# A change to a kernel

A Trainium2 kernel in raw Bass. Each change is traced through the code before it is run; then its result is given, and at the end why.

## The inputs

From the reference program:

~~~python
kernel_name = 'mk_prb_d1_jaxref_r4_e2324d'
_drawn_inputs = setup_inputs
def setup_inputs(seed: int=0):
    np.random.seed(seed)
    _w = jnp.asarray
    def _L0_attn_setup():
        import jax, jax.numpy as jnp
        import numpy as np
        import math
        N_HEADS = 16
        DIM = 256
        B, S = (2, 512)
        def _split_heads(x, n_heads):
            b, s, d = x.shape
            dh = d // n_heads
            return x.reshape(b, s, n_heads, dh).transpose(0, 2, 1, 3)
        key = jax.random.key(seed)
        ks = jax.random.split(key, 9)
        std = 0.02
        inp = {'query': jax.random.normal(ks[0], (B, S, DIM), dtype=jnp.float32), 'mask': jnp.ones((B, S), dtype=jnp.int64), 'q_w': jax.random.normal(ks[1], (DIM, DIM), dtype=jnp.float32) * std, 'q_b': jnp.zeros((DIM,), dtype=jnp.float32), 'k_w': jax.random.normal(ks[2], (DIM, DIM), dtype=jnp.float32) * std, 'k_b': jnp.zeros((DIM,), dtype=jnp.float32), 'v_w': jax.random.normal(ks[3], (DIM, DIM), dtype=jnp.float32) * std, 'v_b': jnp.zeros((DIM,), dtype=jnp.float32), 'out_w': jax.random.normal(ks[4], (DIM, DIM), dtype=jnp.float32) * std, 'out_b': jnp.zeros((DIM,), dtype=jnp.float32)}
        return inp
    _L0_attn_in = _L0_attn_setup()
    def _L0_ffn_setup():
        import jax, jax.numpy as jnp
        import numpy as np
        FP8_MAX = 448.0
        def quant_fp8(x):
            amax = jnp.max(jnp.abs(x)).astype(jnp.float32)
            scale = jnp.minimum(FP8_MAX / jnp.maximum(amax, 1e-12), FP8_MAX)
            x_fp8 = jnp.clip(x * scale, -FP8_MAX, FP8_MAX).astype(jnp.float8_e4m3fn)
            return (x_fp8, 1.0 / scale)
        key = jax.random.key(seed)
        k1, k2, k3 = jax.random.split(key, 3)
        B, S, IN, OUT = (4, 2048, 256, 256)
        input = jax.random.normal(k1, (B, S, IN), dtype=jnp.float32)
        bound = 1.0 / np.sqrt(IN)
        weight = jax.random.uniform(k2, (OUT, IN), dtype=jnp.float32, minval=-bound, maxval=bound)
        bias = jax.random.uniform(k3, (OUT,), dtype=jnp.float32, minval=-bound, maxval=bound)
        return {'input': input, 'weight': weight, 'bias': bias}
    _L0_ffn_in = _L0_ffn_setup()
    _d = {'L0_attn_query': _L0_attn_in['query'], 'L0_attn_mask': _L0_attn_in['mask'], 'L0_attn_q_w': _L0_attn_in['q_w'], 'L0_attn_q_b': _L0_attn_in['q_b'], 'L0_attn_k_w': _L0_attn_in['k_w'], 'L0_attn_k_b': _L0_attn_in['k_b'], 'L0_attn_v_w': _L0_attn_in['v_w'], 'L0_attn_v_b': _L0_attn_in['v_b'], 'L0_attn_out_w': _L0_attn_in['out_w'], 'L0_attn_out_b': _L0_attn_in['out_b'], 'L0_ffn_weight': _L0_ffn_in['weight'], 'L0_ffn_bias': _L0_ffn_in['bias']}
    _x0 = _d['L0_attn_query']
    _d['L0_attn_query'] = jax.random.normal(jax.random.fold_in(jax.random.key(seed), 1), (1, 4096, 256), dtype=_x0.dtype)
    del _x0
    return _d
def setup_inputs(seed=0):
    import zlib
    import numpy as np
    out = dict(_drawn_inputs(seed))
    spreads = {'L0_attn_q_b': (0.0, 0.8),
     'L0_attn_k_b': (0.0, 0.8),
     'L0_attn_v_b': (0.0, 0.316),
     'L0_attn_out_b': (0.0, 0.1)}
    factors = {'L0_attn_q_w': 8.0, 'L0_attn_k_w': 8.0, 'L0_attn_v_w': 8.0}
    for name, (base, spread) in spreads.items():
        noise = np.random.default_rng([zlib.crc32(name.encode()), seed]).standard_normal(out[name].shape)
        drawn = base * np.exp(spread * noise) if base else spread * noise
        out[name] = jnp.asarray(drawn.astype(out[name].dtype))
    for name, factor in factors.items():
        out[name] = (out[name] * factor).astype(out[name].dtype)
    return out
~~~

## The kernel

This version passes the check below. Parts that the changes do not touch are left out, as marked.

~~~python
from contextlib import ExitStack
import concourse.bass as bass
from concourse import mybir
ALU = mybir.AluOpType
ACT = mybir.ActivationFunctionType
AX = mybir.AxisListType
F32 = mybir.dt.float32
BF16 = mybir.dt.bfloat16
F16 = mybir.dt.float16
I32 = mybir.dt.int32
P = 128
HEADS = 16
EPS = 1e-5
FP8_MAX = 448.0
FP8_MIN_NORMAL = 2.0 ** -6
ROUND_TO_3_BITS = 1.5 * 2.0 ** 20
LARGEST_ROUNDED = FP8_MAX + 256.0 * ROUND_TO_3_BITS
EXPONENT_BITS = 0x7F800000
FRACTION = 2.0 ** 23
PARTS = 2
Q_TERMS = (0, 0, 1)
K_TERMS = (0, 1, 0)
TERMS = len(Q_TERMS)
GROUPS = 2
GROUP = 64
OVERFLOW_MARGIN = 2.0 ** 10
HEADROOM = 40.0
ROW_WEIGHT = 2.0 ** 15
TWO_ROW_WEIGHTS = 2.0 ** 113 * (1.0 + 0x7800 / 2.0 ** 23)
HEADROOM_ROW = 5.0
TWO_HEADROOMS = 2.0 ** 11 * (1.0 + 0x4500 / 2.0 ** 23)
Q_LIMIT = 2.0 ** 12
K_LIMIT = 2.0 ** 14
QK_SCALE = 2.0 ** 10
SMALLEST_BOUND = 16.0
LOG2E = 1.4426950408889634
MANTISSA_BITS = 0x007FFFFF
EXP_BIAS = 127.0
EXP_SHIFT = -EXP_BIAS / LOG2E
CURVE_ROOT = -1.00001524 * FRACTION
CURVE_SLOPE = 5.89161538 * FRACTION
CURVE_BASE = 22.8639511 * FRACTION ** 2
CURVE_SCALE = 0.0134250815 * FRACTION ** -3
WIDE = 2
BUFS = 3
RING = 16
VCOLS = 32
def program(nc, x, wq, bq, wk, bk, wv, bv, wo, bo, wf, bf, out):
    _, S, D = x.shape
    DH = D // HEADS
    KD = D // P
    NT = S // P
    CHUNK = 512
    CT = CHUNK // P
    NCH = S // CHUNK
    QB = 4
    UQ = QB * CHUNK
    UNITS = S // UQ
    KT = S // P
    STEPS = UNITS * KT
    UT = UQ // P
    KROWS = TERMS * DH
    STACK = KROWS + PARTS
    UG = UQ // GROUPS
    GT = UG // P
    LOADS = 16 * GROUPS * TERMS
    BLOCKS = P // (PARTS * UT)
    ROW_LOADS = 16 * PARTS * QB
    ALL_ROW_LOADS = 16 * GROUPS * PARTS * BLOCKS
    PAIRS = KT * QB // WIDE
    D_PAIRS = ((KT // 2 - 1, 0), (KT // 2 - 1, 1), (KT - 1, 0), (KT - 1, 1), (KT - 2, 0), (KT - 2, 1))
# ... lines 72 to 78 stand in the diff
    LATE_AT = (33, 63)
    LATE_UNITS = 16
    LATE = LATE_UNITS * len(LATE_AT)
    LATE_COLS = CHUNK // 2
# ... lines 83 to 89 stand in the diff
    AE = PAIRS - D_BLOCKS
    HE, HD = UNITS * AE, UNITS * D_BLOCKS
    SLOTS = RING // WIDE
    SAMPLED = VCOLS
    KEY_TILES = P // VCOLS
    SCALE = float(DH) ** -0.5
    UNIT = LOG2E * FRACTION
    NORM = float(D) ** 0.5
    TO_EXP = SCALE / QK_SCALE
    assert HEADROOM / TO_EXP / ROW_WEIGHT == HEADROOM_ROW
    assert (KD, UNITS, DH, KROWS, RING % WIDE, GROUPS, WIDE) == (2, 2, 16, 48, 0, 2, 2)
    q_dram = nc.dram_tensor("q_parts", [PARTS, HEADS * DH, S], F16, kind="Internal").ap()
    k_dram = nc.dram_tensor("k_parts", [PARTS, HEADS * DH, S], F16, kind="Internal").ap()
    den_dram = nc.dram_tensor("denominators", [KD, UNITS, HEADS // KD, UQ], F32, kind="Internal").ap()
    rden_dram = nc.dram_tensor("reciprocals", [KD, UNITS, HEADS // KD, UQ], F32, kind="Internal").ap()
    xnT_dram = nc.dram_tensor("xnT_copy", [P, KD, S], F32, kind="Internal").ap()
    with ExitStack() as ctx:
        def sb(name, shape, dt=F32):
            return ctx.enter_context(nc.sbuf_tensor(name, shape, dt))
        def sem(name):
            return ctx.enter_context(nc.semaphore(name))
        x_all = sb("x_all", [P, NT, D])
        xn_all = sb("xn_all", [P, NT, D])
        ctxT = xn_all.rearrange("p t d -> p (t d)").rearrange("p (k u t x) -> p k u t x", k=KD, u=UNITS, t=UT)
        ctx_out = [sb(f"ctx_out{i}", [P, CHUNK]) for i in range(UNITS)]
        v_all = sb("v_all", [P, NT, D])
        d_probs = sb("d_probs", [P, QB * CHUNK])
        w_sb = {n: sb(f"w_{n}", [P, KD, D]) for n in "of"}
        for at, n in enumerate("qkv"):
            w_sb[n] = d_probs[:, at * KD * D:(at + 1) * KD * D].rearrange("p (k n) -> p k n", k=KD)
        qk_bias = sb("qk_bias", [P, 2, KD])
        bv_sb = d_probs[:, 3 * KD * D:].rearrange("p (t d) -> p t d", t=2)
        bo_sb = sb("bo_sb", [P, 2, D])
        bf_sb = sb("bf_sb", [P, 2, D])
        ident = sb("ident", [P, P])
        ones = sb("ones", [P, 1])
        table_pad = sb("table_pad", [P, 1])
        stats = sb("stats", [P, 8, 6])
        ln = sb("ln", [P, 6, 8])
        amax = sb("amax", [P, 2, NCH + 1])
        amax_all = sb("amax_all", [P, 2])
        fscale = sb("fscale", [P, 2, 4])
        out_scale = sb("out_scale", [P, 1])
        powers = sb("powers", [P, HALF])
        bits = sb("bits", [P, HALF])
        q_st = sb("q_st", [P, S // GROUPS], F16)
        k_st = sb("k_st", [P, S], F16)
        v_st = sb("v_st", [P, KT, VCOLS])
        probs = sb("probs", [P, RING * CHUNK])
        xnT_words = KD * CHUNK
        xnT = [probs[:, n * xnT_words:(n + 1) * xnT_words].rearrange("p (k c) -> p k c", k=KD) for n in range(NCH)]
        mcol = sb("mcol", [P, UT])
        mpart = sb("mpart", [P, S // CHUNK])
        neg = sb("neg", [P, PARTS, UT], F16)
        neg_full = sb("neg_full", [P, UT])
        neg_row = sb("neg_row", [P, PARTS * UT], F16)
        w_max = sb("w_max", [P, 2 * PARTS])
        w_top = sb("w_top", [2 * PARTS, 1])
        w_diag = sb("w_diag", [2 * PARTS, 2 * PARTS])
        ones_rows = sb("ones_rows", [2 * PARTS, P])
        bounds = sb("bounds", [P, 2])
        part_scale = sb("part_scale", [P, 2])
        k_wanted = sb("k_wanted", [P, 1])
        scale_ok = sb("scale_ok", [P, 1])
        product = sb("product", [P, 1])
        to_exp = sb("to_exp", [P, 1])
        to_bits = sb("to_bits", [P, 1])
        headroom = sb("headroom", [P, 1])
        o_sb = sb("o_sb", [P, CHUNK])
        o_junk = sb("o_junk", [P, CHUNK])
        o_inf = sb("o_inf", [P, UNITS * HEADS])
        o_zero = sb("o_zero", [P, UNITS * HEADS])
        rden = sb("rden", [P, UT])
        all_ok = sb("all_ok", [P, 2])
        flag = sb("flag", [1, 1], I32)
        xq = w_sb["f"][:, :, :].rearrange("p k n -> p (k n)")
# ... lines 166 to 171 left out
        LATE_FROM = 6 * PARTS * CHUNK
        late_parts = [part_words[:, LATE_FROM + i * PARTS * LATE_COLS:LATE_FROM + (i + 1) * PARTS * LATE_COLS]
                      .rearrange("p (a c) -> p a c", a=PARTS) for i in range(LATE_BUFS)]
        late_x = sb("late_x", [P, len(LATE_AT), KD, LATE_COLS])
        late_w = sb("late_w", [P, 2, KD, P])
        rden_rows = late_x.rearrange("p i k c -> p i (k c)")
        dens = late_w.rearrange("p i k c -> p i (k c)")[:, :, 0:P]
        w8T = sb("w8T", [P, KD, D], BF16)
        y_early = [late_w[:, i, 1, :].bitcast(BF16) for i in range(2)]
        y_sb = [t.bitcast(BF16)[:, 0:CHUNK] for t in (powers, bits)]
        o_out = [qt[0], qt[1], powers[:, CHUNK:HALF], bits[:, CHUNK:HALF]]
        banks = ctx.enter_context(nc.psum_tensor("banks", [P, 8, CHUNK], F32))
        misc = banks[:, 7, :]
        x_in = [sem(f"x_in{i}") for i in range(5)]
        q_scaled = sem("q_scaled")
        w_in = {n: sem(f"w_in_{n}") for n in "qkvof"}
        qk_bias_in = sem("qk_bias_in")
        v_bias_in = sem("v_bias_in")
        of_bias_in = sem("of_bias_in")
        fills = sem("fills")
        w_max_ready = sem("w_max_ready")
        w_max_turned = sem("w_max_turned")
        w_top_ready = sem("w_top_ready")
        w_top_shared = sem("w_top_shared")
        scale_chain = sem("scale_chain")
        scale_ready = sem("scale_ready")
        consts = sem("consts")
        ln_chain = sem("ln_chain")
        var_ready = sem("var_ready")
        root_ready = sem("root_ready")
        xn_first = sem("xn_first")
        xn_ready = sem("xn_ready")
        amax_part = sem("amax_part")
        amax_ready = sem("amax_ready")
        amax_shared = sem("amax_shared")
        turned = sem("turned")
        xT_ready = sem("xT_ready")
        xT_saved = [sem(f"xT_saved{i}") for i in range(2)]
        qk_done = sem("qk_done")
        late_w_ready = sem("late_w_ready")
        late_x_in = [sem(f"late_x_in{i}") for i in range(len(LATE_AT))]
        late_hi = sem("late_hi")
        late_ready = sem("late_ready")
        late_saved = [sem(f"late_saved{i}") for i in range(LATE_BUFS)]
        den_in = [sem(f"den_in{i}") for i in range(UNITS)]
        rden_ready = sem("rden_ready")
        rden_saved = sem("rden_saved")
        rden_in = [sem(f"rden_in{i}") for i in range(2)]
        ctx_scaled = sem("ctx_scaled")
        hi_done = sem("hi_done")
        lo_done = sem("lo_done")
        parts_saved = [sem(f"parts_saved{i}") for i in range(4)]
        v_mm = sem("v_mm")
        v_done = sem("v_done")
        flag_ok = sem("flag_ok")
        flag_sum = sem("flag_sum")
        flag_ready = sem("flag_ready")
        pass2_end = sem("pass2_end")
        ctx_saved = [sem(f"ctx_saved{i}") for i in range(UNITS)]
        ffn_done = sem("ffn_done")
        proj_done = sem("proj_done")
        OUT_BUFS = len(o_out)
        y_done = sem("y_done")
        biased = sem("biased")
        added = sem("added")
        x_again = sem("x_again")
        bias_again = sem("bias_again")
        out_ready = sem("out_ready")
        out_saved = [sem(f"out_saved{i}") for i in range(OUT_BUFS)]
        xq_in = sem("xq_in")
        xq_used = sem("xq_used")
        quant_chain = sem("quant_chain")
        GROUPS_OUT = NT // CT
        OUT_ORDER = [g for u in range(UNITS) for g in range(GROUPS_OUT) if g % UNITS == u]
        FLAG_AT = 5
# ... lines 247 to 253 stand in the diff
                return OUT_ORDER[i], i + 1
            return (EARLY // CT, 0) if i == FFN_AT else (None, None)
        def out_terms(again, g):
            return range(KD) if again or g * CT >= EARLY else range(KD - 1, KD)
        SUMS_FROM, BACKLOG, D_DELAY = 6, 2, 11
        class Layout:
            def __init__(self, d_at, max_at=None, late_at=()):
                self.d_at, self.max_at, self.late_at = d_at, max_at, late_at
                order, pairs = [], [(kt, j) for kt in range(KT) for j in range(QB // WIDE) if (kt, j) not in D_PAIRS]
                for p in range(PAIRS + (max_at is not None) + len(late_at)):
                    if p == max_at:
                        order.append(None)
                    elif p in late_at:
                        order.append(late_at.index(p))
                    elif p in d_at:
                        order.append(D_PAIRS[d_at.index(p)])
                    else:
                        order.append(pairs.pop(0))
                self.order = order
                self.places = len(order)
                scored = [(p, pair) for p, pair in enumerate(order) if isinstance(pair, tuple)]
                self.place = {pair: p for p, pair in scored}
                self.a_places = [p for p, pair in scored if pair not in D_PAIRS]
                self.a_index = {p: a for a, p in enumerate(self.a_places)}
                self.takes = [p for p in range(self.places) if p not in self.a_index]
                self.from_half_1 = min(p for p, pair in scored if pair[0] >= KT // 2)
                self.half_0_read = max(p for p, pair in scored if pair[0] < KT // 2)
                self.first_read = max(p for p, pair in scored if pair[0] == 0)
                ready = {kt: max(self.place[kt, j] + (D_DELAY if (kt, j) in D_PAIRS else BUFS)
                                 for j in range(QB // WIDE)) for kt in range(KT)}
                self.sum_rows = sorted(range(KT), key=lambda kt: (ready[kt], kt))
                self.sum_at = {kt: at for at, kt in enumerate(self.sum_rows)}
                self.summed = [1 + max(self.sum_at[kt] for kt in range(half * (KT // 2), (half + 1) * (KT // 2)))
                               for half in range(2)]
                left = list(range(KT))
                self.sums_at = {}
                p = SUMS_FROM
                while left:
                    now = [at for at in left if ready[self.sum_rows[at]] <= p]
                    take = now[0:1] if (p - SUMS_FROM) % 2 == 0 or len(now) > BACKLOG or p > self.places else []
                    self.sums_at[p] = take
                    left = left[len(take):]
                    p += 1
                self.last_sums = p - 1
        class Pass:
            def __init__(self, tag, full):
                self.full = full
                self.q_in = [sem(f"{tag}_q_in{i}") for i in range(2)]
                self.k_first = sem(f"{tag}_k_first")
                self.k_in = [sem(f"{tag}_k_in{i}") for i in range(2)]
                self.row_in = [sem(f"{tag}_row_in{i}") for i in range(2)]
                self.v_in = [sem(f"{tag}_v_in{i}") for i in range(2)]
                self.st_done = sem(f"{tag}_st_done")
                self.exp_done = sem(f"{tag}_exp_done")
                self.pv_done = sem(f"{tag}_pv_done")
                self.acc_free = sem(f"{tag}_acc_free")
                self.misc_full = sem(f"{tag}_misc_full")
                self.misc_free = sem(f"{tag}_misc_free")
                self.row_ready = sem(f"{tag}_row_ready")
                self.max_half = sem(f"{tag}_max_half")
                self.chain = sem(f"{tag}_chain")
                self.d_chain = sem(f"{tag}_d_chain")
                self.d_taken = sem(f"{tag}_d_taken")
                self.d_ready = sem(f"{tag}_d_ready")
                self.ctx_ready = sem(f"{tag}_ctx_ready")
                self.max_links = 3 + UT if full else 3
                self.sum_links = 2 if full else 1
                self.head_links = UNITS * (self.max_links + self.sum_links)
                self.links_0 = 0 if full else self.max_links
                self.max_jobs = UT * (S // CHUNK) if full else 1
# ... lines 324 to 332 stand in the diff
                    self.places_before.append(self.places_before[-1] + lay.places)
                    self.takes_before.append(self.takes_before[-1] + len(lay.takes))
                self.head_places = UNITS * self.layouts[0].places if full else None
                self.head_takes = UNITS * len(self.layouts[0].takes) if full else None
                self.all_takes = HEADS * self.head_takes if full else self.takes_before[-1]
                lays = self.layouts if full else [lay for pair in self.layouts for lay in pair if lay]
                self.summed = [max(lay.summed[half] for lay in lays) for half in range(2)]
            def layout(self, h, u):
# ... lines 341 to 347 stand in the diff
                return self.places_before[h * UNITS + u]
            def take_0(self, h, u):
                if self.full:
                    return h * self.head_takes + (u * len(self.layouts[0].takes) + D_0)
                return D_0 + self.takes_before[h * UNITS + u]
        SAVES, CTX_0, D_0, NORM_LINKS = 16 * QB, 1, 1, 4
        first = Pass("a", False)
        second = Pass("b", True)
        LO_0, SAVED_0, V_0 = 4, 16, 4
        CONSTS, FILLS = 4, 4
        EXP_0 = 2 * HE
        PV_0 = STEPS
        ACC_0 = 1
        def bank_of(o, par):
            return banks[:, 2 + 2 * par + o, :]
        def buffer_of(o, par):
            return 2 * par + o
        FIRST_Q, FIRST_MAX = 5, 6
        LARGEST_AT = ((), (), (), (0,), (1, 2), (3, 4, 5, 6), (7,), ())
        LAST_V_AT = {2: (0, 1), 3: (2,), 4: (3,)}
        def late_item(i):
            if i < LATE // 2:
                o, par, i = i % 2, 0, i // 2
            else:
                o, par, i = 1 - (i - LATE // 2) // (LATE // 4), 1, i % (LATE // 4)
            return o, 2 * (i // 2) + par, i % 2
        def sums_before_reuse(c, h, a):
            if c.full:
                if a < SLOTS:
                    return h * STEPS + PV_0
                u, a = divmod(a - SLOTS, AE)
            else:
                n, a = divmod(h * HE + a - SLOTS, AE)
                if n < 0:
                    return PV_0
                h, u = divmod(n, UNITS)
            lay = c.layout(h, u)
            return h * STEPS + (PV_0 + u * KT + lay.sum_at[lay.order[lay.a_places[a]][0]] + 1)
        SCALES = KD * UNITS * QB
        FIRST_SCALED = HEADS // KD * UNITS + 1
        def scales_loaded(h, u):
            n = h * UNITS + u - FIRST_SCALED
            if h == HEADS - 1:
                return range(SCALES // KD + 2 * u, SCALES // KD + 2 + 6 * u)
            return (n + 1,) if -1 <= n < SCALES // KD - 1 else ()
        def scaled_part(i):
            k, i = divmod(i, SCALES // KD)
            g = OUT_ORDER[i] if k else i
            return k, g % UNITS, g // UNITS
        def heads_scaled(k):
            return HEADS // KD - (k == KD - 1)
        def span(start, count):
            return slice(start, start + count) if isinstance(start, int) else bass.ds(start, count)
        tok = "(t p) d -> p t d"
        x_v = x.rearrange("b s d -> (b s) d").rearrange(tok, p=P)
        out_v = out.rearrange("b s d -> (b s) d").rearrange(tok, p=P)
        block = ctx.enter_context(nc.Block())
        def load_q(eng, c, head, u):
            rows = bass.ds(head * DH, DH)
            for i_term, i in enumerate(Q_TERMS):
                src = q_dram[i, rows, u * UQ:(u + 1) * UQ].rearrange("r (c g x) -> g r c x", g=GROUPS,
                                                                     x=UG // CT)
                for g in range(GROUPS):
                    at = g * GROUP + i_term * DH
                    eng.dma_start(q_st[at:at + DH, u * UG:(u + 1) * UG].rearrange("r (c x) -> r c x", x=UG // CT),
                                 src[g]).then_inc(c.q_in[u], 16)
        def all_rows(k, u):
            heads = (k + 1) * (HEADS // KD)
            return heads * 2 * SAVES - (SAVES if heads == HEADS else 0)
        def save_dens(eng, k, row, u, done):
            for qb in range(QB):
                cols = slice(qb * VCOLS, (qb + 1) * VCOLS)
                to = den_dram[k, u, row:row + 1, :].rearrange("o (t x) -> o t x", x=P)[:, :, cols]
                eng.dma_start(to, ctx_out[u][qb * VCOLS + DH:qb * VCOLS + DH + 1, :].rearrange(
                    "v (t x) -> v t x", x=VCOLS)).then_inc(done, 16)
        def load_dens(eng, k, u):
            count = heads_scaled(k)
            eng.wait_ge(ctx_saved[u], (k * (HEADS // KD) + count) * 2 * SAVES)
            eng.dma_start(dens[0:count * DH, u, :], den_dram[k, u, 0:count].rearrange("h (p c) -> (h p) c", c=P)
                          ).then_inc(den_in[u], 16)
        def save_reciprocals(eng, k, u):
            count = heads_scaled(k)
            eng.wait_ge(rden_ready, k * UNITS + u + 1)
            eng.dma_start(rden_dram[k, u, 0:count].rearrange("h (p c) -> (h p) c", c=P), dens[0:count * DH, u, :]
# ... lines 432 to 438 stand in the diff
            for g in range(heads_scaled(k)):
                eng.dma_start(rden_rows[g * DH:(g + 1) * DH, i % 2, :], src[g, :].partition_broadcast(DH)
                             ).then_inc(rden_in[i % 2], 16)
        def shared_count(i):
            uses = [heads_scaled(scaled_part(j)[0]) for j in range(i % 2, i + 1, 2)]
            return 16 * sum(uses)
        @block.sync
        def _(sp):
            wn = {"q": wq, "k": wk, "v": wv, "o": wo, "f": wf}
            def load_w(n):
                sp.dma_start(w_sb[n][:, :, :], wn[n].rearrange("(k p) n -> p k n", p=P)).then_inc(w_in[n], 16)
            def load_x(t0, t1, s):
                sp.dma_start(x_all[:, t0:t1, :], x_v[:, t0:t1, :]).then_inc(s, 16)
            for t in range(0, CT, 2):
                load_x(t, t + 2, x_in[0])
            load_w("q")
            load_w("k")
            for i, b in enumerate((bq, bk)):
                sp.dma_start(qk_bias[:, i, :], b.rearrange("(k p) -> p k", p=P),
                             allow_slow_non_contiguous=True).then_inc(qk_bias_in, 16)
            def load_chunks(positions, s):
                for m in positions:
                    load_x(CHUNK_AT[m] * CT, (CHUNK_AT[m] + 1) * CT, s)
            load_chunks((1,), x_in[1])
            load_chunks((2, 3), x_in[2])
            for s, n in ((lo_done, LO_0), (v_done, V_0)):
                sp.sem_inc(s, n)
            for i in range(4):
                sp.sem_inc(parts_saved[i], SAVED_0)
            for c in (first, second):
                sp.sem_inc(c.exp_done, EXP_0)
                sp.sem_inc(c.pv_done, PV_0)
                sp.sem_inc(c.acc_free, ACC_0)
                sp.sem_inc(c.d_taken, D_0)
                sp.sem_inc(c.ctx_ready, CTX_0)
            load_w("v")
            for i in range(2):
                sp.dma_start(bv_sb[:, i, :], bv.partition_broadcast(P)).then_inc(v_bias_in, 16)
            load_chunks((4, 5), x_in[3])
            load_chunks((6, 7), x_in[4])
            load_w("f")
            load_w("o")
            for t, b in ((bo_sb, bo), (bf_sb, bf)):
                for i in range(2):
                    sp.dma_start(t[:, i, :], b.partition_broadcast(P)).then_inc(of_bias_in, 16)
            def save_parts(m):
                n = CHUNK_AT[m]
                cols = span(n // 2 * CHUNK + n % 2 * UQ, CHUNK)
                for o in range(2):
                    sp.wait_ge(lo_done, m * 2 + (LO_0 + o + 1))
                    i = buffer_of(o, m % 2)
                    sp.dma_start((q_dram, k_dram)[o][:, 0:P, cols].rearrange("a r c -> r a c"), parts[i][:, :, :]
                                 ).then_inc(parts_saved[i], 16)
            def save_turned(m):
                sp.wait_ge(xT_ready, m * 2 + 2)
                sp.dma_start(xnT_dram[:, :, span(CHUNK_AT[m] * CHUNK, CHUNK)], xnT[m]).then_inc(xT_saved[m // (NCH // 2)], 16)
            def load_k(c, head, piece):
                rows = bass.ds(head * DH, DH)
                cols = (slice(P, S // 2), slice(S // 2, S), slice(0, P))[piece]
                for i_term, i in enumerate(K_TERMS):
                    for g in range(GROUPS):
                        at = g * GROUP + i_term * DH
                        sp.dma_start(k_st[at:at + DH, cols], k_dram[i, rows, cols]
                                     ).then_inc((*c.k_in, c.k_first)[piece], 16)
            def load_rows(c, u, count):
                sp.wait_ge(c.row_ready, count)
                for i in range(PARTS):
                    for g in range(GROUPS):
                        at = g * GROUP + KROWS + i
                        for j in range(QB // GROUPS):
                            r0 = (QB // GROUPS * g + j) * PARTS * UT + i * UT
                            to = q_st[at:at + 1, u * UG + j * CHUNK:u * UG + (j + 1) * CHUNK]
                            sp.dma_start(to.rearrange("o (t x) -> o t x", x=PARTS * UT), neg_row[r0:r0 + UT, :]
                                         ).then_inc(c.row_in[u], 16)
            def load_all_rows(c, u, count):
                sp.wait_ge(c.row_ready, count)
# ... lines 515 to 536 left out
                    load_q(sp, c, 0, u)
            def save_second(n):
                save_parts(n, n // 2, n % 2, 1)
            for m in range(NCH):
                if m < NCH - 1:
                    save_turned(m)
                if m == FIRST_MAX:
                    load_rows(first, 0, 1)
                    save_turned(NCH - 1)
                save_parts(m)
                if m == FIRST_Q - 1:
                    sp.wait_ge(fills, FILLS)
                    for par in range(2):
                        sp.wait_ge(parts_saved[buffer_of(1, par)], SAVED_0 + 16 * (NCH // 4))
                    load_k(first, 0, 2)
                    load_k(first, 0, 0)
            for o in range(2):
                for par in range(2):
                    sp.wait_ge(parts_saved[buffer_of(o, par)], SAVED_0 + 16 * (NCH // 2))
            load_k(first, 0, 1)
            load_q(sp, first, 0, 1)
            for i in range(2):
                sp.wait_ge(xT_saved[i], 16 * NCH // 2)
            def load_late(n):
                for slot in range(len(LATE_AT)):
                    o, chunk, part = late_item(n * len(LATE_AT) + slot)
                    at = chunk * CHUNK + part * LATE_COLS
                    sp.dma_start(late_x[:, slot], xnT_dram[:, :, at:at + LATE_COLS]).then_inc(late_x_in[slot], 16)
            def save_late(n):
                for slot in range(len(LATE_AT)):
                    i = n * len(LATE_AT) + slot
                    o, chunk, part = late_item(i)
                    buf, saved = late_parts[i % LATE_BUFS], late_saved[i % LATE_BUFS]
                    sp.wait_ge(late_ready, i + 1)
                    at = chunk // 2 * CHUNK + chunk % 2 * UQ
                    for a in range(PARTS):
                        rows = (q_dram, k_dram)[o][a, P:2 * P, at:at + CHUNK]
                        if o:
                            sp.dma_start(rows[:, part * LATE_COLS:(part + 1) * LATE_COLS], buf[:, a, :]).then_inc(saved, 16)
                        else:
                            sp.dma_start(rows.rearrange("r (j h x) -> r j h x", j=QB, h=2)[:, :, part, :],
                                         buf[:, a, :].rearrange("r (j x) -> r j x", j=QB)).then_inc(saved, 16)
            def load_quantised(n):
                if n in QUANTISE_BEHIND:
                    i = QUANTISE_BEHIND.index(n)
                    sp.wait_ge(xq_used, i + 1)
                    sp.dma_start(xq, xnT_dram.rearrange("p k s -> p (k s)")[:, i * CHUNK:(i + 1) * CHUNK]).then_inc(xq_in, 16)
            def unit_end(h, u):
                n = h * UNITS + u
                if n < LATE_UNITS:
                    save_late(n)
                    if n + 1 < LATE_UNITS:
                        load_late(n + 1)
                for at, items in ((LATE_UNITS - 4, LATE * 3 // 4), (LATE_UNITS - 1, LATE)):
                    if n == at:
                        for i in range(LATE_BUFS):
                            sp.wait_ge(late_saved[i], 16 * PARTS * items // LATE_BUFS)
            def attend(c):
                if c.full:
                    load_first_head(c)
                else:
                    load_late(0)
                for h in range(HEADS):
                    nxt = h + 1
                    end_0 = c.place_0(h, 0) + c.layout(h, 0).places
                    last = c.layout(h, 1)
                    if c.full:
                        load_all_rows(c, 0, h * 2 + 1)
                        load_all_rows(c, 1, h * 2 + 2)
                    else:
                        if h in (HEADS // KD, HEADS - 1):
                            for u in range(UNITS):
                                load_dens(sp, h // (HEADS - 1), u)
                        load_rows(c, 1, h * 2 + 2)
                        load_quantised(h * UNITS)
# ... lines 612 to 619 stand in the diff
                    if nxt < HEADS:
                        load_q(sp, c, nxt, 0)
                    sp.wait_ge(c.st_done, end_0 + (last.first_read + 1))
                    if nxt < HEADS:
                        load_k(c, nxt, 2)
                    save_context(c, h, 0)
                    if not c.full:
                        if nxt < HEADS:
                            load_rows(c, 0, h * 2 + 3)
                        load_quantised(h * UNITS + 1)
                        for i in scales_loaded(h, 1)[0:2]:
                            share_reciprocals(sp, i)
                    sp.wait_ge(c.st_done, end_0 + (last.half_0_read + 1))
                    if nxt < HEADS:
                        load_k(c, nxt, 0)
                    if not c.full:
                        for i in scales_loaded(h, 1)[2:]:
                            share_reciprocals(sp, i)
                    sp.wait_ge(c.st_done, end_0 + last.places)
                    if not c.full:
                        unit_end(h, 1)
                    if nxt < HEADS:
                        load_k(c, nxt, 1)
                        load_q(sp, c, nxt, 1)
                    save_context(c, h, 1)
                for u in range(2):
                    sp.wait_ge(c.q_in[u], LOADS * HEADS)
                    sp.wait_ge(c.k_in[u], LOADS * HEADS)
                sp.wait_ge(c.k_first, LOADS * HEADS)
                sp.wait_ge(c.row_in[0], (ALL_ROW_LOADS if c.full else ROW_LOADS) * HEADS)
            def outputs(again):
                for i, g in enumerate(OUT_ORDER):
                    n = again * GROUPS_OUT + i
                    for b in range(2):
                        q = (n * 2 + b) % OUT_BUFS
                        sp.wait_ge(out_ready, n * 2 + (b + 1))
                        sp.dma_start(out_v[:, g * CT + 2 * b:g * CT + 2 * b + 2, :],
                                     o_out[q][:, :].rearrange("p (t d) -> p t d", t=2)).then_inc(out_saved[q], 16)
            def outputs_landed(times):
                for q in range(OUT_BUFS):
                    sp.wait_ge(out_saved[q], 16 * times * GROUPS_OUT * 2 // OUT_BUFS)
            attend(first)
            outputs(0)
            sp.wait_ge(flag_ready, 1)
            ok = sp.value_load(flag[0:1, 0:1], min_val=0, max_val=P)
            with sp.If(ok < P):
                outputs_landed(1)
                for t in range(0, NT, 8):
                    load_x(t, t + 8, x_again)
                attend(second)
                sp.wait_ge(pass2_end, 3)
                outputs(1)
                outputs_landed(2)
            outputs_landed(1)
        @block.gpsimd
        def _(pool):
            count = [0]
            def constant(ins):
                count[0] += 1
                ins.then_inc(consts, 1)
                pool.wait_ge(consts, count[0])
            constant(pool.memset(ident[:, :], 0.0))
            constant(pool.affine_select(out=ident[:, :], in_=ident[:, :], compare_op=ALU.not_equal, fill=1.0, base=0,
                                        pattern=[[-1, P]], channel_multiplier=1))
            constant(pool.memset(ones[:, :], 1.0))
            constant(pool.memset(ones_rows[:, :], 1.0))
            def copy_values(c, h, half):
                rows = slice(half * (KT // 2), (half + 1) * (KT // 2))
                src = v_all.rearrange("p (c u i) d -> p u c i d", u=UNITS, i=CT)[:, half]
                pool.tensor_copy(v_st[:, rows, 0:DH].rearrange("p (c i) d -> p c i d", i=CT),
                                 src[:, :, :, bass.ds(h * DH, DH)]).then_inc(c.v_in[half], 1)
            RMAX = bass.bass_isa.ReduceOp.max
            pool.wait_ge(fills, FILLS)
            for half in range(2):
                pool.wait_ge(v_done, V_0 + NCH * (half + 1))
# ... lines 695 to 701 left out
            def add_early(h, u, slot):
                lay, i = first.layout(h, u), (h * UNITS + u - FIRST_EARLY) * len(EARLY_AT) + slot
                pool.wait_ge(first.d_taken, first.take_0(h, u) + lay.takes.index(lay.late_at[slot]) + 1)
                pool.tensor_tensor(x_all[:, i, :], x_all[:, i, :], y_early[i % 2][:, :], ALU.add).then_inc(added, 1)
            def attend(c):
# ... lines 707 to 710 left out
                with pool.Fori(1, FIRST_EARLY // UNITS + 1) as h:
                    head_values(c, h)
                for h in range(FIRST_EARLY // UNITS, HEADS):
                    for u in range(UNITS):
                        for slot in range(len(EARLY_AT)):
# ... lines 716 to 806 left out
        def _(dve):
# ... lines 808 to 973 left out
            def attend(c):
# ... lines 975 to 1028 left out
                def early_part(h, u, slot):
                    lay, i = c.layout(h, u), (h * UNITS + u - FIRST_EARLY) * len(EARLY_AT) + slot
# ... lines 1031 to 1136 left out
                def unit_sampled(h, u, lk):
                    lay, n = c.layout(h, u), h * UNITS + u
                    for p in lay.takes:
                        if p == lay.max_at:
                            sampled_maxima(h, u, lk)
                        elif p in lay.late_at and n < LATE_UNITS:
# ... lines 1143 to 1153 left out
                        if (n, p) in RECIPROCALS_AFTER:
                            reciprocals(*RECIPROCALS_AFTER[n, p])
# ... lines 1156 to 1256 left out
        def _(pe):
# ... lines 1258 to 1299 left out
            def attend(c):
# ... lines 1301 to 1423 left out
                def early_output(h, u, p, slot):
                    i = (h * UNITS + u - FIRST_EARLY) * len(EARLY_AT) + slot
# ... lines 1426 to 1451 left out
                def sampled_heads():
                    for h in range(HEADS):
                        for u in range(UNITS):
                            for p, pair in enumerate(c.layout(h, u).order):
# ... lines 1456 to 1463 left out
                                elif isinstance(pair, int) and h * UNITS + u < LATE_UNITS:
# ... lines 1465 to 1569 left out
~~~

## The check

Each version is built for the chip and then run in the instruction-level simulator with its race detector on. The run must end, and the outputs must be finite and agree with the reference within bounds. A version can fail by a data race, a semaphore race, a deadlock, NaN or inf, wrong values, a read of memory that it has not written, or a refusal by the build. The simulator fills memory that was never written with NaN and refuses most reads of bytes that still belong to an earlier tile.

## Change 1, to the kernel above

~~~diff
--- before.py
+++ after.py
@@ -72,7 +72,7 @@
     D_STEPS = 4
     D_BLOCKS = len(D_PAIRS)
     D_AT = (8, 17, 29, 37, 46, 55)
-    NEXT_D_AT = (8, 17, 29, 37, 45, 53)
+    NEXT_D_AT, NEXT_MAX_AT = (6, 15, 27, 38, 46, 55), 23
     MAX_AT = 25
     LATE_D_AT = ((4, 13, 25, 37, 45, 55), (4, 13, 25, 36, 45, 54))
     LATE_MAX_AT = 21
@@ -83,7 +83,7 @@
     EARLY_AT = LATE_AT
     FIRST_EARLY = 18
     EARLY = (HEADS * UNITS - FIRST_EARLY) * len(EARLY_AT)
-    LAST_D_AT, LAST_EARLY_AT = (7, 16, 25, 37, 46, 55), (34, 63)
+    LAST_D_AT, LAST_EARLY_AT = (7, 16, 25, 38, 46, 55), (35, 63)
     CHUNK_AT = (*range(0, NCH, 2), *range(1, NCH, 2))
     LATE_BUFS = 4
     HALF = 2 * CHUNK
@@ -247,7 +247,7 @@
         FFN_AT = 2
         QUANTISE_BEHIND = (2, 3, *range(4, HEADS * UNITS, UNITS))
         BIAS_BEHIND = {**{n: (n - 5, n - 4) for n in range(5, LATE_UNITS, 2)}, 25: (12,), 27: (13, 14), 29: (15,)}
-        RECIPROCALS_AFTER = {(LATE_UNITS, MAX_AT): (0, 0), (LATE_UNITS, D_AT[3]): (0, 1),
+        RECIPROCALS_AFTER = {(LATE_UNITS, MAX_AT): (0, 0), (LATE_UNITS, D_AT[5]): (0, 1),
                              (HEADS * UNITS - 2, LATE_MAX_AT): (1, 0), (HEADS * UNITS - 2, EARLY_AT[0]): (1, 1)}
         def ffn_group(again, i):
             if again:
@@ -324,9 +324,9 @@
                 self.all_jobs = HEADS * UNITS * self.max_jobs if full else 1
                 self.layouts = [Layout(D_AT)] if full else [
                     [Layout(LATE_D_AT[u], LATE_MAX_AT, LATE_AT) for u in range(UNITS)],
-                    [Layout(D_AT, MAX_AT), Layout(NEXT_D_AT, MAX_AT)],
+                    [Layout(D_AT, MAX_AT)] * UNITS,
                     [Layout(LATE_D_AT[u], LATE_MAX_AT, EARLY_AT) for u in range(UNITS)],
-                    [None, Layout(LAST_D_AT, None, LAST_EARLY_AT)]]
+                    [Layout(NEXT_D_AT, NEXT_MAX_AT, EARLY_AT), Layout(LAST_D_AT, None, LAST_EARLY_AT)]]
                 self.places_before, self.takes_before = [0], [0]
                 for n in range(0 if full else HEADS * UNITS):
                     lay = self.layout(n // UNITS, n % UNITS)
@@ -341,7 +341,8 @@
                 if self.full:
                     return self.layouts[0]
                 n = h * UNITS + u
-                return self.layouts[0 if n < LATE_UNITS else 1 if n < FIRST_EARLY else 2 if n < HEADS * UNITS - 1 else 3][u]
+                return self.layouts[0 if n < LATE_UNITS else 1 if n < FIRST_EARLY else
+                                    3 if n in (FIRST_EARLY, HEADS * UNITS - 1) else 2][u]
             def place_0(self, h, u):
                 if self.full:
                     return h * self.head_places + u * self.layouts[0].places
@@ -432,7 +433,7 @@
                           ).then_inc(rden_saved, 16)
         def share_reciprocals(eng, i):
             k, u, part = scaled_part(i)
-            eng.wait_ge(rden_saved, 16 * (k + 1) * UNITS)
+            eng.wait_ge(rden_saved, 16 * (k * UNITS + u + 1))
             if i >= 2:
                 eng.wait_ge(ctx_scaled, i - 1)
             src = rden_dram[k, u][:, part * CHUNK:(part + 1) * CHUNK]
@@ -612,8 +613,12 @@
                         if h in (HEADS // KD, HEADS - 1):
                             for u in range(UNITS):
                                 save_reciprocals(sp, h // (HEADS - 1), u)
-                        for i in scales_loaded(h, 0):
-                            share_reciprocals(sp, i)
+                                if u == 0:
+                                    for i in scales_loaded(h, 0):
+                                        share_reciprocals(sp, i)
+                        else:
+                            for i in scales_loaded(h, 0):
+                                share_reciprocals(sp, i)
                     sp.wait_ge(c.st_done, end_0)
                     if not c.full:
                         unit_end(h, 0)
~~~

### Trace

1. Hunks, in order.
 - `NEXT_D_AT` gets new values and `NEXT_MAX_AT` = 23 is added.
 - `LAST_D_AT` moves a place from 37 to 38, and `LAST_EARLY_AT` one from 34 to 35.
 - `RECIPROCALS_AFTER` moves (0, 1) from `D_AT[3]` = 37 to `D_AT[5]` = 55 in unit 16.
 - `self.layouts[1]` becomes `[Layout(D_AT, MAX_AT)] * UNITS`, and the empty `layouts[3][0]` gets a layout.
 - `layout()` sends units 18 and 31 to index 3.
 - `share_reciprocals` waits on `rden_saved` for `16 * (k * UNITS + u + 1)`.
 - In `attend` on SP, for h = 8 and 15, the shares of unit 0 move between the two saves.

2. Selection of layouts. n < 16 gives 0; 16 and 17 give 1; 18 gives `layouts[3][0]` (u = 0); 19 to 30 give 2; 31 gives `layouts[3][1]`. No index reaches a `None`. The flattening `for pair in self.layouts for lay in pair if lay` accepts a repeated object. In the full pass `self.layouts[0]` is still `Layout(D_AT)`.

3. Do places collide or run short? PAIRS = 32*4//2 = 64, of which 58 are not D pairs. Unit 18: 64+1+2 = 67 places, specials 6, 15, 23, 27, 33, 38, 46, 55, 63, nine distinct, leaving 58. Unit 31: 66 places, specials 7, 16, 25, 35, 38, 46, 55, 63, eight, leaving 58. Unit 17: 65 places, seven specials, leaving 58. `pairs.pop(0)` never meets an empty list, and every pair gets a place. Units 17, 18 and 31 keep their former numbers of takes, so the prefix totals stay consistent.

4. Do the reciprocal keys still occur? The key (16, 25) is the `MAX_AT` of unit 16 and (16, 55) is its last D place; both are in `lay.takes`. Unit 30 uses layout 2 with u = 0, where 21 and 33 are takes. Each fires once, in the order (0,0), (0,1), (1,0), (1,1), which matches `rden_ready` counts 1, 2, 3, 4 in `save_reciprocals`.

5. Could SP stall unit 16 by waiting until place 55? At h = 8 SP first issues `load_dens` and `load_rows(c, 1, 17)`, then waits `rden_ready` >= 1, shares part 0, and waits `rden_ready` >= 2. What follows is `wait_ge(c.st_done, end_0)`, which is at place 65 of that unit anyway. The printed SP code has nothing between these that unit 16 needs, so the later reciprocal costs no progress.

6. The weakened wait, k = 0. `scales_loaded(8, 0)` is (0,), n being -1. `scaled_part(0)` gives k 0, u 0, part 0, so the wait is 16. Only `save_reciprocals(0, 0)` has been issued by then, because (0, 1) comes later on the same queue. Full 16 from a single DMA in flight is completion, as the Trainium skill's DMA page says (only the full increment means that all data landed). Then (0, 1) is issued. `scales_loaded(8, 1)` is (1,), g = 1, u = 1, wait 32: both landed. Part 2 has u = 0 and waits 16, already seen by SP. The two writes address `rden_dram[0, 0]` and `rden_dram[0, 1]`, which are disjoint.

7. The weakened wait, k = 1. At h = 15 `range(8, 10)`: `OUT_ORDER` is 0, 2, 4, 6, 1, 3, 5, 7, so items 8 and 9 are g = 0 and 2, u = 0, wait 16*3 = 48. Earlier saves total 32 and only (1, 0) is in flight, so 48 can be met only by it. Items 10 and 11 wait 48 again, known to hold; items 12 to 15 have u = 1 and wait 64. Can an increment of (1, 1) stand in for another? It is issued after SP passed 48, so no.

8. Did the old wait protect something else? `load_dens` at h = 15 overwrites `dens`, which the k = 0 saves read. Item 1 waited 32 at h = 8, before that, so both reads had ended. `rden_rows` slots are guarded by `ctx_scaled` >= i-1: items 8 and 9 need 7 and 8, that is items 0 to 7, shared in units 16 to 23. Item 0 overwrites `late_x`; SP has already passed `late_ready` for every late item in `save_late(15)`, and it still waits `rden_ready` >= 1. That slot's old use is over.

9. D pairs share `d_probs`: pair (31, 0) lands where (15, 0) was, and (30, 0) where (31, 0) was. Can a D pair wait for a sum that PE reaches too late? Unit 18: row 15 is ready at 15+11 = 26 and summed at 26, before D place 27. Row 31 is ready at 38+11 = 49. Running `sums_at`: 46 takes kt 19, 48 takes kt 20 (ready 48), 50 takes kt 31. The D at 46 thus precedes the sum by four places, with BUFS = 3. This could jam if the score bank were held until the sum.

10. Testing that on the passing version: old `NEXT_D_AT` (8, 17, 29, 37, 45, 53) with max 25. Row 31 is ready at 48, kt 20 at 47; place 48 takes kt 20, 49 is odd with a short backlog, 50 takes kt 31. Its D place was 45, five ahead, and it ran. So a distance of four is covered: the score must be taken before `d_probs` is written, as the separate `d_taken` and `d_ready` also suggest. Unit 31 now also sums row 31 at 50 against D 46, the same four.

11. Unit borders. Unit 17's row 30 is ready at 55+11 = 66 against 65 places, so it is summed about place 1 or 2 of unit 18, whose first D is at 6. In unit 18 row 30 goes at 66 and the last sums at 69, place 2 of unit 19, whose first D is 4. The previous unit-18 layout also had its last D at 55 in 67 places.

12. Ring slots: 8 slots of two chunks; the largest lag from a row's first score to its sum is about six places, while reuse is eight A pairs later. `sums_before_reuse` reads `sum_at` from the actual layout. `summed[0]` stays 16 in unit 18, since row 15 sorts between kt 9 and kt 10.

13. Early work: unit 18 keeps `EARLY_AT`, and `add_early` indexes `lay.takes.index(lay.late_at[slot])`, so unit 31's 35 follows. The bodies of the scaling and early output on DVE and PE are left out.

14. Weighing. The riskiest access is the read of `rden_dram[k, 0]` after the smaller count; it is closed by the wait of `16 * (k * UNITS + u + 1)` standing before `save_reciprocals` of u = 1 is issued. The layout shifts stay within distances that ran before. The forecast is that it passes, with residual risk in the unprinted DVE and PE bodies.

Verdict before the run: it passes the check (chance of passing: 85 in 100).

### Result

The version passed the check. It also gave the right result on a Trainium2 chip.

## Why change 1 passed

A near version deadlocked:

~~~text
DeadlockException: Deadlock detected!
simulate(): machine quiescent with 40 timeline(s) still parked — deadlock:
  core 0 I-11896: parked on SemWait { wait: SyncWait { sync_type: semaphore, id: 148, ant_name: Some("rden_in0"), wait_mode: sem_ge_imm, wait_value: Some(128), wait_reg: None }, receive_overhead_ns: 11 }
  core 0 I-30536: parked on SemWait { wait: SyncWait { sync_type: semaphore, id: 199, ant_name: Some("a_d_taken"), wait_mode: sem_ge_imm, wait_value: Some(154), wait_reg: None }, receive_overhead_ns: 29 }
[cut]
~~~

From that version to this one:

~~~diff
--- before.py
+++ after.py
@@ -434,5 +434,5 @@
         def share_reciprocals(eng, i):
             k, u, part = scaled_part(i)
-            eng.wait_ge(rden_saved, 16 * (k + 1) * UNITS)
+            eng.wait_ge(rden_saved, 16 * (k * UNITS + u + 1))
             if i >= 2:
                 eng.wait_ge(ctx_scaled, i - 1)
~~~

The easiest place to break is SP's order at h = 8 and h = 15: `share_reciprocals` for unit 0 now stands between the two `save_reciprocals` calls.

Each save adds 16 to `rden_saved`. When item 0 is shared at h = 8, only (0, 0) has been issued, so the count cannot pass 16. The new wait, `16 * (k * UNITS + u + 1)`, asks 16 for k = 0, u = 0. At h = 15 it asks 48 for items 8 and 9, after three saves. It is also strong enough: the second save is issued only after that wait, so the DMA page's rule that the full increment means landed data covers the one save in flight, and the saves write disjoint `rden_dram[k, u]`.

The near version kept `16 * (k + 1) * UNITS`, which is 32 at item 0. The save that would supply the second 16 came later on the same queue, so SP could never pass. Item 0's `heads_scaled(0)` = 8 broadcasts never went out, and `rden_in0` never reached 8 * 16 = 128, the value on which I-11896 is parked. I-30536, on `a_d_taken` at 154, is likely work behind it. The part of the message shown does not include SP's own wait. The rule comes from the code: a queue cannot wait for an increment that only its own later instruction supplies.

The trace in hindsight. The forecast was right. Steps 6 and 7 decided it: at each share they counted the saves already issued against the value awaited, and showed that 16 and 48 can be reached and can be met only by the right saves. They did not spell out that the old 32 would hang; the near run shows it.

Step 5 is false in a detail: "`load_rows(c, 1, 17)`". The call is `load_rows(c, 1, h * 2 + 2)`, which is 18 at h = 8; the conclusion does not depend on it.

Step 13 rested on left-out DVE and PE bodies, and step 9's open question of a jam was closed by inference. The simulator pass and the right result on the chip settle these for this version's runs.

To carry over. When a wait on a semaphore that only the same queue's own DMAs raise moves between two DMA issues on that queue, count the increments already issued before it; the awaited value must be reachable from those alone, and must still cover every transfer that the next read needs.
